# A change to a kernel

A Trainium2 kernel in raw Bass. Each change is traced through the code before it is run; then its result is given, and at the end why.

## The inputs

From the reference program:

~~~python
kernel_name = 'mk_lm_tower_d2_tok_ids1024_r4_09b19f'
~~~

The reference program's inputs, by name, type and shape:

~~~text
x: int32 [2, 1024]
L0_tok_W0: float32 [8000, 512]
L0_tok_W1: float32 [512, 256]
L0_attn_w_qkv: float32 [768, 256]
L0_attn_w_proj: float32 [256, 256]
L0_attn_b_proj: float32 [256]
L0_ffn_router_w: float32 [8, 256]
L0_ffn_router_b: float32 [8]
L0_ffn_gate_up_w: float32 [8, 512, 256]
L0_ffn_gate_up_b: float32 [8, 512]
L0_ffn_down_w: float32 [8, 256, 256]
L0_ffn_down_b: float32 [8, 256]
L1_attn_Wq: float32 [256, 256]
L1_attn_Wk: float32 [256, 256]
L1_attn_Wv: float32 [256, 256]
L1_attn_Wo: float32 [256, 256]
L1_ffn_w1: float32 [1024, 256]
L1_ffn_b1: float32 [1024]
L1_ffn_w2: float32 [256, 1024]
L1_ffn_b2: float32 [256]
~~~

## The kernel

This version passes the check below. Parts that the changes do not touch are left out, as marked.

~~~python
from contextlib import ExitStack
import concourse.bass as bass
from concourse import mybir
F32 = mybir.dt.float32
F32R = mybir.dt.float32r
BF16 = mybir.dt.bfloat16
I32 = mybir.dt.int32
U32 = mybir.dt.uint32
ALU = mybir.AluOpType
ACT = mybir.ActivationFunctionType
AX = mybir.AxisListType
P = 128
# ... lines 13 to 15 left out
def lm_tower(nc, ids, W0, w1_tok, wqkv0, wproj0, bproj0, router_w, router_b, expert_w, gate_up_b,
# ... lines 17 to 19 left out
    D = out.shape[1]
    B = 2
    TB = NT // B
    T = TB * P
    KT = KD // P
    KC = D // P
    H, HD = 16, 16
    G = H // 4
    NG = B * G
# ... lines 29 to 36 left out
    NC_ = T // 512
    NS = len(STRIPS)
    UNITS = [(m, heads) for m in range(NS) for heads in (((0, 1, 2, 3),) if STRIPS[m][2] <= 256 else ((0, 1), (2, 3)))]
    NU = len(UNITS)
    OF_STRIP = [[u for u in range(NU) if UNITS[u][0] == m] for m in range(NS)]
    LAST = {qc: max(m for m, s in enumerate(STRIPS) if s[0] == qc) for qc in range(QC)}
    scratch = nc.dram_tensor("qk_parts", (2, 2, 3, B * D, T), BF16, kind="Internal").ap()
    with ExitStack() as ctx:
# ... lines 45 to 54 left out
        h = sb("h", [P, NT, D])
        w1t_sb = sb("w1t_sb", [P, KT, D])
        wqkv_sb = [sb(f"wqkv_sb{n}", [P, KC, 3 * D]) for n in range(2)]
        wproj_sb = [sb(f"wproj_sb{n}", [P, KC, D]) for n in range(2)]
        bproj_sb = sb("bproj_sb", [P, D])
# ... lines 60 to 64 left out
        dnb_sb = sb("dnb_sb", [NE, D])
        w1T = [sb(f"w1T{n}", [P, KC, HC * P], F32R) for n in range(2)]
        w2T = [sb(f"w2T{n}", [P, HC, D], F32R) for n in range(2)]
        b1_sb = sb("b1_sb", [P, HC])
        b2_sb = sb("b2_sb", [P, D])
# ... lines 70 to 90 left out
        def embed_phase():
            with ExitStack() as scope:
                rows = sb("rows", [P, TB, KD], scope=scope)
                rowsT = sb("rowsT", [P, 2, KD], scope=scope)
                raw_w1 = sb("raw_w1", [P, HC, D], scope=scope)
                raw_w2 = sb("raw_w2", [P, KC, HC * P], scope=scope)
                sgn_w1 = sb("sgn_w1", [P, HC, D], scope=scope)
# ... lines 98 to 105 left out
                def _(sp):
                    sp.dma_start(ids_sb[:], ids).then_inc(w_in["ids"], 16)
                    sp.dma_start(w1t_sb[:], w1_tok).then_inc(w_in["tok"], 16)
                    sp.dma_start(raw_w1[:], w1).then_inc(w_in["mlp"], 16)
                    sp.dma_start(raw_w2[:], w2).then_inc(w_in["mlp"], 16)
                    sp.dma_start(wqkv_sb[0][:], wqkv0).then_inc(w_in["qkv0"], 16)
                    for dst, src in ((wqkv_sb[1], wqkv1), (wproj_sb[0], wproj0), (wproj_sb[1], wproj1),
                                     (rw_sb, router_w), (gub_sb, gate_up_b), (dnb_sb, down_b),
                                     (b1_sb, b1)):
                        sp.dma_start(dst[:], src).then_inc(w_in["rest"], 16)
                    for dst, src in ((bproj_sb, bproj0), (rb_sb, router_b), (b2_sb, b2)):
                        sp.dma_start(dst[:], src.to_broadcast((P, src.shape[1]))).then_inc(w_in["rest"], 16)
                @block.gpsimd
                def _(pool):
# ... lines 120 to 132 left out
                    for b in range(B):
                        for t in range(TB):
                            pool.wait_ge(rows_T, 1 + b * (t + 1))
                            nc.gpsimd.indirect_dma_start(
                                rows[:, t, :], None, W0,
                                bass.IndirectOffsetOnAxis(ap=idc[:, b * TB + t:b * TB + t + 1], axis=0),
# ... lines 139 to 144 left out
                def _(dve):
# ... lines 146 to 151 left out
                    nc.vector.tensor_scalar(tok_scale[:], idf[:], 0.0, float(D) ** 0.5, ALU.not_equal,
# ... lines 153 to 164 left out
                    nc.vector.tensor_scalar(alpha[:, 0:HC], alpha[:, 0:HC], 1.0 / D, None,
# ... lines 166 to 192 left out
                def _(pe):
                    pe.wait_ge(const_made, 1 + 9)
                    pe.wait_ge(w_in["tok"], 1 + 16)
                    with pe.Fori(0, B) as b:
                        for t in range(TB + 1):
# ... lines 198 to 204 left out
                            if t >= 1:
                                pe.wait_ge(rows_Tc, 1 + TB * b + t)
                                pe.wait_ge(h_ready, 1 + TB * b + max(t - 2, 0))
                                for k in range(KT):
                                    last = nc.tensor.matmul(ps[:, 2 + (t - 1) % 2, 0:D],
# ... lines 210 to 222 left out
                def _(act):
                    act.wait_ge(ids_ready, 1 + 1)
                    with act.Fori(0, B) as b:
                        for t in range(TB + 1):
# ... lines 227 to 231 left out
                            if t >= 1:
                                act.wait_ge(emb_done, 1 + TB * b + t)
                                plain(act)
                                nc.scalar.activation(h[:, b * TB + t - 1, :], ps[:, 2 + (t - 1) % 2, 0:D], ACT.Copy,
                                                     scale=tok_scale[:, bass.ds(b * TB + t - 1, 1)]).then_inc(h_ready, 1)
# ... lines 237 to 258 left out
        def ln_scalar(act, n, dst):
            for c in range(NC_):
                for k in range(KC):
                    act.wait_ge(xn_T, 1 + 4 * n + KC * c + k + 1)
                    plain(act)
                    nc.scalar.activation(dst(k, c), ps[:, KC * c + k, :], ACT.Copy).then_inc(xT_done, 1)
# ... lines 265 to 280 left out
        qk_out = [sem("qk_out0"), sem("qk_out1")]
        NF = 2 * KC * NC_
        SCALE = HD ** -0.5
        def qkv_phase(layer, v_all, stacks):
            with ExitStack() as scope:
                xn = sb(f"xn{layer}", [P, TB, D], scope=scope)
                xT = sb(f"xT{layer}", [P, B, KC, T], scope=scope)
                splits = sb(f"splits{layer}", [P, 2, 3, 512], BF16, scope=scope)
                rest = sb(f"rest{layer}", [P, 2, 512], scope=scope)
                block = scope.enter_context(nc.Block())
                def factor(u):
                    return SCALE if u < NF // 2 else 1.0
                n0, m0 = B * 2 * layer, B * layer
                @block.vector
                def _(dve):
                    for b in range(B):
                        ln_vector(dve, n0 + b, b, xn)
                    with dve.Fori(0, B) as b:
                        m = b + m0
                        for u in range(NF):
                            dve.wait_ge(qk_hi, 1 + NF * m + u + 1)
                            nc.vector.scalar_tensor_tensor(rest[:, u % 2, :], ps[:, 4 + u % 2, :], factor(u),
                                                           splits[:, u % 2, 0, :], ALU.mult,
                                                           ALU.subtract).then_inc(qk_r, 1)
                            dve.wait_ge(qk_r, 1 + NF * m + u + 1)
                            nc.vector.tensor_copy(splits[:, u % 2, 1, :], rest[:, u % 2, :]).then_inc(qk_mid, 1)
                            dve.wait_ge(qk_mid, 1 + NF * m + u + 1)
                            nc.vector.tensor_tensor(splits[:, u % 2, 2, :], rest[:, u % 2, :], splits[:, u % 2, 1, :],
                                                    ALU.subtract).then_inc(qk_lo, 1)
                @block.scalar
                def _(act):
                    def transposed(b):
                        ln_scalar(act, n0 + b, lambda k, c: xT[:, b, k, c * 512:(c + 1) * 512])
                    def qk_high(b):
                        m = m0 + b
                        for u in range(NF):
                            act.wait_ge(qk_ps, 1 + NF * m + u + 1)
                            act.wait_ge(qk_out[u % 2], 1 + 16 * (NF // 2 * m + u // 2))
                            nc.scalar.activation(splits[:, u % 2, 0, :], ps[:, 4 + u % 2, :], ACT.Copy,
                                                 scale=factor(u)).then_inc(qk_hi, 1)
                    def v_out(b):
                        for t in range(TB):
                            act.wait_ge(v_ps, 1 + TB * (m0 + b) + t + 1)
                            nc.scalar.activation(v_all[:, t, b * D:(b + 1) * D], ps[:, 6 + t % 2, 0:D],
                                                 ACT.Copy).then_inc(v_done, 1)
                    ln_deviation(act, n0)
                    transposed(0)
                    ln_deviation(act, n0 + 1)
                    qk_high(0)
                    transposed(1)
                    v_out(0)
                    qk_high(1)
                    v_out(1)
                @block.tensor
                def _(pe):
                    def qk(b):
                        m = m0 + b
                        pe.wait_ge(xT_done, 1 + 4 * (n0 + b + 1))
                        for u in range(NF):
                            qk, f, c = u // 4, u // 2 % 2, u % 2
                            pe.wait_ge(qk_r, 1 + max(NF * m + u - 1, 0))
                            for k in range(KC):
                                last = nc.tensor.matmul(ps[:, 4 + u % 2, :],
                                                        wqkv_sb[layer][:, k, qk * D + f * P:qk * D + (f + 1) * P],
                                                        xT[:, b, k, c * 512:(c + 1) * 512],
                                                        start=(k == 0), stop=(k == KC - 1))
                            last.then_inc(qk_ps, 1)
                    def v(b):
                        for t in range(TB):
                            pe.wait_ge(v_done, 1 + max(TB * (m0 + b) + t - 1, 0))
                            for k in range(KC):
                                last = nc.tensor.matmul(ps[:, 6 + t % 2, 0:D], xT[:, b, k, t * P:(t + 1) * P],
                                                        wqkv_sb[layer][:, k, 2 * D:3 * D],
                                                        start=(k == 0), stop=(k == KC - 1))
                            last.then_inc(v_ps, 1)
                    if layer == 0:
                        pe.wait_ge(w_in["qkv0"], 1 + 16)
                    else:
                        pe.wait_ge(w_in["rest"], 1 + 16 * 10)
                    ln_tensor(pe, n0, xn)
                    qk(0)
                    ln_tensor(pe, n0 + 1, xn)
                    v(0)
                    qk(1)
# ... lines 365 to 380 stand in the diff
                        pool.wait_ge(w_in["rest"], 1 + 16 * 10)
                        with pool.Fori(0, B) as b:
                            pool.wait_ge(xn_done, 1 + TB * (b + 1))
                            for t in range(TB):
                                nc.gpsimd.tensor_tensor(h[:, b * TB + t, :], h[:, b * TB + t, :], bproj_sb[:],
                                                        ALU.add).then_inc(res_bias, 1)
        stack_in = [[sem(f"stack_in{n}{i}") for i in range(3)] for n in range(2)]
        vg_made, vg_ready = sem("vg_made"), sem("vg_ready")
        pv_done, oT_done, o_ps, dsum_done, rden_done, attn_done = (
            sem(n) for n in ("pv_done", "oT_done", "o_ps", "dsum_done", "rden_done", "attn_done"))
        def load_stack(sp, layer, it, i, stacks):
            for qk, parts in ((0, Q_PARTS), (1, K_PARTS)):
                for r, part in enumerate(parts):
                    src = scratch[layer, qk, part, bass.ds(it * CW, CW), :]
                    sp.dma_start(stacks[r * HD:(r + 1) * HD, i, qk, :, :],
                                 src.rearrange("(j d) t -> d j t", d=HD)).then_inc(stack_in[layer][i], 16)
        def make_vg(pool, layer, vg):
            nc.gpsimd.memset(vg[:], 0.0).then_inc(vg_made, 1)
            pool.wait_ge(vg_made, 1 + 2 * layer + 1)
            nc.gpsimd.memset(vg[:, :, :, :, HD:HD + 1], 1.0).then_inc(vg_made, 1)
            pool.wait_ge(vg_made, 1 + 2 * layer + 2)
        def copy_values(it, i, vg, v_all):
            nc.gpsimd.tensor_copy(vg[:, i, :, :, 0:HD], v_all[:, :, bass.ds(it * CW, CW)].rearrange(
                "p t (j d) -> p t j d", j=4)).then_inc(vg_ready, 1)
        def place(u, j):
            m, heads = UNITS[u]
            col = heads.index(j) * (STRIPS[m][2] if len(heads) == 4 else 512)
            return col // 512, col % 512
        def filled(buf, u):
            m, heads = UNITS[u]
            cols = STRIPS[m][2]
            return buf[:, 0:2, 0:cols] if len(heads) == 2 else buf[:, 0:4 * cols // 512, :]
        def pe_scores(first_bank, u, stack, rows_):
            m, heads = UNITS[u]
            qc, i, cols = STRIPS[m]
            diag = i >= 4 * qc
            q0 = qc * 512 + 512 - cols
            for j in heads:
                bank, col = place(u, j)
                last = nc.tensor.matmul(ps[:, first_bank + bank, col:col + cols],
                                        stack[0:rows_, 1, j, i * P:(i + 1) * P], stack[0:rows_, 0, j, q0:q0 + cols],
                                        start=True, stop=not diag)
                if diag:
                    last = nc.tensor.matmul(ps[:, first_bank + bank, col:col + P], identb[:], mask_kq[:],
                                            start=False, stop=True)
            return last
        def ready_strip(u):
            return [m for m in range(NS) if u == OF_STRIP[m][-1]]
        def pe_values(pe, n, m, bank, vg, prob):
            qc, i, cols = STRIPS[m]
            if m == 0:
                pe.wait_ge(vg_ready, 1 + n + 1)
            if i == 0:
                pe.wait_ge(oT_done, 1 + QC * n + qc)
            for j in range(4):
                u = [u for u in OF_STRIP[m] if j in UNITS[u][1]][0]
                half, col = place(u, j)
                last = nc.tensor.matmul(ps[32 * j:32 * j + 32, bank, 512 - cols:512], vg[:, i, j, :],
                                        prob(u)[:, half, col:col + cols], start=(i == 0), stop=(m == LAST[qc]))
            last.then_inc(pv_done, 1)
        def act_sums(act, n, qc, bank, oT):
            act.wait_ge(pv_done, 1 + NS * n + LAST[qc] + 1)
            act.wait_ge(o_ps, 1 + QC * n + qc)
            nc.scalar.activation(oT[:], ps[:, bank, :], ACT.Copy).then_inc(oT_done, 1)
        def pe_token_major(pe, n, qc, bank, oT):
            pe.wait_ge(oT_done, 1 + QC * n + qc + 1)
            pe.wait_ge(attn_done, 1 + QC * n + qc)
            for i in range(4):
                last = nc.tensor.transpose(ps[:, bank, i * P:(i + 1) * P], oT[:, i * P:(i + 1) * P], ident[:])
            last.then_inc(o_ps, 1)
        def dve_norm(dve, layer, n, it, qc, bank, dsum, rden, attn):
            o = ps[:, bank, :].rearrange("p (i j c) -> p i j c", i=4, j=4)
            dve.wait_ge(o_ps, 1 + QC * n + qc + 1)
            nc.vector.tensor_scalar(dsum[:], o[:, :, :, HD], 1e-9 if layer == 0 else 0.0, None,
                                    ALU.add).then_inc(dsum_done, 1)
            dve.wait_ge(dsum_done, 1 + QC * n + qc + 1)
            nc.vector.reciprocal(rden[:], dsum[:]).then_inc(rden_done, 1)
            dve.wait_ge(rden_done, 1 + QC * n + qc + 1)
            nc.vector.tensor_tensor(
                attn[:, qc * 4:qc * 4 + 4, bass.ds(it * CW, CW)].rearrange("p i (j d) -> p i j d", j=4), o[:, :, :, 0:HD],
                rden[:].rearrange("p i (j o) -> p i j o", o=1).to_broadcast((P, 4, 4, HD)),
                ALU.mult).then_inc(attn_done, 1)
        def turn(step, lag, after):
            return [qc for qc in range(QC) if step == OF_STRIP[LAST[qc]][-1] + lag + after]
        def reach(n):
            return 1 + (max(n, 0) if isinstance(n, int) else n)
        def values_used(n, u, size):
            if u >= size:
                return NS * n + UNITS[u - size][0] + 1
            return 0 if isinstance(n, int) and n == 0 else NS * (n - 1) + UNITS[u - size + NU][0] + 1
        def over_groups(eng, per, tail, step):
            def rest(it, rnd, i, last):
                for s in range(tail, NU):
                    step(it, rnd, i, s)
                for s in range(tail):
                    if not last:
                        step(it + 1, rnd + (i + 1) // per, (i + 1) % per, s)
                    step(it, rnd, i, NU + s)
            for s in range(tail):
                step(0, 0, 0, s)
            rounds = (NG - 2) // per
            with eng.Fori(0, rounds) as rnd:
                for i in range(per):
                    rest(per * rnd + i, rnd, i, False)
            for it in range(per * rounds, NG):
                rest(it, it // per, it % per, it == NG - 1)
        sc_ps, cap_done, e_done, ln_done, mx_done = (
            sem(n) for n in ("sc_ps", "cap_done", "e_done", "ln_done", "mx_done"))
        sq_done = {e: sem(f"sq_{e}") for e in ("pool", "dve", "act")}
        SQ = ["pool" for u in range(NU)]
        def count(flags, u=NU - 1):
            return sum(1 for x in flags[:u + 1] if x)
        def softplus_attention(v_all, stacks, attn):
            LAG, NP = 7, 10
            TAIL = NP + 1
            with ExitStack() as scope:
                probs = sb("soft_probs", [P, NP, 2, 512], scope=scope)
                soft = sb("soft", [P, 3, 2, 512], scope=scope)
                vg = sb("vg0", [P, 3, TB, 4, 32], scope=scope)
                oT = sb("oT0", [P, 512], scope=scope)
                dsum = sb("dsum0", [P, 4, 4], scope=scope)
                rden = sb("rden0", [P, 4, 4], scope=scope)
                block = scope.enter_context(nc.Block())
                def ring(i, u):
                    return (NU * i + u) % 3
                def sc(i, u):
# ... lines 507 to 515 stand in the diff
                    def step(it, rnd, i, s):
                        if s == 0:
                            pe.wait_ge(stack_in[0][i], 1 + 16 * 12 * (rnd + 1))
                        if s < NU:
                            pe.wait_ge(mx_done, reach(NU * it + s - 2))
                            pe_scores(2 * ring(i, s), s, stacks[:, i], KR).then_inc(sc_ps, 1)
                        v = s - LAG
                        for m in ready_strip(v):
                            for e in ("pool", "dve", "act"):
                                if e in [SQ[u] for u in OF_STRIP[m]]:
                                    own = [x == e for x in SQ]
                                    pe.wait_ge(sq_done[e], 1 + count(own) * it + count(own, v))
                            pe_values(pe, it, m, 6, vg[:, i], lambda u: probs[:, u % NP])
                        for qc in turn(s, LAG, 2):
                            pe_token_major(pe, it, qc, 7, oT)
                    over_groups(pe, 3, TAIL, step)
                @block.scalar
                def _(act):
                    act.preload_act_table_set("natural_log_exp_and_others")
                    def step(it, rnd, i, s):
                        if s < NU:
                            x = filled(soft[:, ring(i, s)], s)
                            act.wait_ge(cap_done, 1 + NU * it + s + 1)
                            nc.scalar.activation(x, x, ACT.Exp).then_inc(e_done, 1)
                            act.wait_ge(e_done, 1 + NU * it + s + 1)
                            nc.scalar.activation(x, x, ACT.Ln, bias=1.0).then_inc(ln_done, 1)
                        v = s - 4
                        if 0 <= v < NU and SQ[v] == "act":
                            pr = filled(probs[:, v % NP], v)
                            act.wait_ge(mx_done, 1 + NU * it + v + 1)
                            nc.scalar.activation(pr, pr, ACT.Square).then_inc(sq_done["act"], 1)
                        for qc in turn(s, LAG, 0):
                            act_sums(act, it, qc, 6, oT)
                    over_groups(act, 3, TAIL, step)
                @block.vector
                def _(dve):
                    def step(it, rnd, i, s):
                        if s < NU:
                            dve.wait_ge(sc_ps, 1 + NU * it + s + 1)
                            nc.vector.tensor_scalar(filled(soft[:, ring(i, s)], s), sc(i, s), CAP, None,
                                                    ALU.min).then_inc(cap_done, 1)
                        v = s - 1
                        if 0 <= v < NU:
                            pr = filled(probs[:, v % NP], v)
                            x = filled(soft[:, ring(i, v)], v)
                            dve.wait_ge(ln_done, 1 + NU * it + v + 1)
                            dve.wait_ge(pv_done, 1 + values_used(it, v, NP))
                            nc.vector.tensor_tensor(pr, sc(i, v), x, ALU.max).then_inc(mx_done, 1)
                            if SQ[v] == "dve":
                                dve.wait_ge(mx_done, 1 + NU * it + v + 1)
                                nc.vector.tensor_tensor(pr, pr, pr, ALU.mult).then_inc(sq_done["dve"], 1)
                        for qc in turn(s, LAG, 3):
                            dve_norm(dve, 0, it, it, qc, 7, dsum, rden, attn)
                    over_groups(dve, 3, TAIL, step)
                @block.gpsimd
                def _(pool):
                    make_vg(pool, 0, vg)
                    for i in range(2):
                        copy_values(i, i, vg, v_all)
                    def step(it, rnd, i, s):
                        if s < NU and SQ[s] == "pool":
                            pr = filled(probs[:, s % NP], s)
                            pool.wait_ge(mx_done, 1 + NU * it + s + 1)
                            nc.gpsimd.tensor_tensor(pr, pr, pr, ALU.mult).then_inc(sq_done["pool"], 1)
                        if s == TAIL and not (isinstance(it, int) and it >= NG - 2):
                            pool.wait_ge(pv_done, 1 + NS * it)
                            copy_values(it + 2, (i + 2) % 3, vg, v_all)
                    over_groups(pool, 3, TAIL, step)
        at_ps, at_done, proj_ps, proj_done = sem("at_ps"), sem("at_done"), sem("proj_ps"), sem("proj_done")
        def proj_phase(layer, attn):
            with ExitStack() as scope:
                attnT = sb(f"attnT{layer}", [P, 2, KC, 512], scope=scope)
                block = scope.enter_context(nc.Block())
                NQ = NT // 4
                @block.tensor
                def _(pe):
                    for n in range(NQ + 1):
                        if n < NQ:
                            for k in range(KC):
                                pe.wait_ge(at_done, 1 + KC * (NQ * layer + max(n - 1, 0)))
                                for i in range(4):
                                    b, t = n * 4 // TB, n * 4 % TB + i
                                    src = attn[:, t, b * D + k * P:b * D + (k + 1) * P]
                                    last = nc.tensor.transpose(ps[:, KC * (n % 2) + k, i * P:(i + 1) * P], src, ident[:])
                                last.then_inc(at_ps, 1)
                        if n >= 1:
                            pe.wait_ge(at_done, 1 + KC * (NQ * layer + n))
                            for i in range(4):
                                t = (n - 1) * 4 + i
                                pe.wait_ge(proj_done, 1 + NT * layer + max(t - 3, 0))
                                for k in range(KC):
                                    last = nc.tensor.matmul(ps[:, 4 + t % 4, 0:D],
                                                            attnT[:, (n - 1) % 2, k, i * P:(i + 1) * P],
                                                            wproj_sb[layer][:, k, :], start=(k == 0), stop=(k == KC - 1))
                                last.then_inc(proj_ps, 1)
                @block.scalar
                def _(act):
                    for n in range(NQ):
                        for k in range(KC):
                            act.wait_ge(at_ps, 1 + KC * (NQ * layer + n) + k + 1)
                            act.wait_ge(proj_ps, 1 + NT * layer + 4 * max(n - 1, 0))
# ... lines 617 to 619 left out
                def _(dve):
                    for t in range(NT):
                        dve.wait_ge(proj_ps, 1 + NT * layer + t + 1)
                        nc.vector.tensor_tensor(h[:, t, :], h[:, t, :], ps[:, 4 + t % 4, 0:D],
# ... lines 624 to 635 left out
        WC = GUC + 2 * D
        def products(dst, lhs, rhs, n_k, stop=True):
            terms = [(k, a, b) for k in range(n_k) for a, b in ((0, 0), (1, 0), (0, 1))]
            for n, (k, a, b) in enumerate(terms):
                last = nc.tensor.matmul(dst, lhs(a, k), rhs(b, k), start=(n == 0), stop=(n == len(terms) - 1))
            return last
        def over_experts(eng, hidden, down, split):
# ... lines 643 to 651 left out
            with eng.Fori(0, NE // 2 - 1) as rnd:
# ... lines 653 to 658 left out
        def experts_phase():
            with ExitStack() as scope:
                xn = sb("ffn_xn", [P, TB, D], scope=scope)
# ... lines 662 to 685 left out
                def _(sp):
                    for e in range(2):
                        sp.dma_start(raw[:, e, :], expert_w[e, :, :]).then_inc(ew_in[e], 16)
                    with sp.Fori(0, NE // 2 - 1) as rnd:
                        for par in range(2):
                            sp.wait_ge(wl_done, 1 + 2 * rnd + par + 1)
                            sp.dma_start(raw[:, par, :], expert_w[2 * rnd + par + 2, :, :]).then_inc(ew_in[par], 16)
# ... lines 693 to 708 left out
                def _(dve):
                    with dve.Fori(0, B) as b:
                        ln_vector(dve, b + B, b, xn)
                        ln_low_parts(dve, b + B, lambda k, c: x_hl[0][:, k, bass.ds(b * T + c * 512, 512)],
                                     lambda k, c: x_hl[1][:, k, bass.ds(b * T + c * 512, 512)])
# ... lines 714 to 760 left out
                    def down(e, par, c):
                        for t in range(4):
                            tile = 4 * c + t
                            dve.wait_ge(dn_ps, 1 + 4 * (NCH * e + c) + t + 1)
                            nc.vector.scalar_tensor_tensor(h[:, tile, :], ps[:, 4 + t, 0:D],
                                                           cw[:, tile, e:e + 1] if isinstance(e, int) else
                                                           cw[:, tile, bass.ds(e, 1)],
# ... lines 768 to 776 left out
                def _(act):
                    with act.Fori(0, B) as b:
                        ln_deviation(act, b + B)
                        ln_scalar(act, b + B, lambda k, c: x_hl[0][:, k, bass.ds(b * T + c * 512, 512)])
# ... lines 781 to 810 left out
                def _(pe):
                    with pe.Fori(0, B) as b:
                        pe.wait_ge(xlo_done, 1 + 4 * b)
                        ln_tensor(pe, b + B, xn)
                    pe.wait_ge(xlo_done, 1 + 8)
                    pe.wait_ge(rw_split, 1 + 2)
                    for n in range(NCH + 1):
                        if n < NCH:
                            pe.wait_ge(rT_done, 1 + max(n - 2, 0))
                            products(ps[0:NE, 4 + n % 3, :], lambda x, k: rw_hl[x][:, k, :],
                                     lambda x, k: x_hl[x][:, k, n * 512:(n + 1) * 512], KC).then_inc(rT_ps, 1)
                        if n >= 1:
                            pe.wait_ge(rT_done, 1 + n)
                            for t in range(4 * n - 4, 4 * n):
                                last = nc.tensor.transpose(ps[:, 7, t * NE:(t + 1) * NE],
                                                           rT[:, n - 1, t % 4 * P:(t % 4 + 1) * P], ident[0:NE, 0:NE])
                            last.then_inc(r_ps, 1)
                    def hidden(e, par, c):
                        if c == 0:
                            pe.wait_ge(wh_done, 1 + e + 1)
                            pe.wait_ge(wl_done, 1 + e + 1)
                        for hc in range(2):
                            pe.wait_ge(g_done, reach(2 * (NCH * e + c) + hc - 1))
                            for gu in range(2):
                                f = gu * 2 * P + hc * P
                                last = products(ps[:, 2 * hc + gu, :], lambda x, k: guw[x][:, par, k, f:f + P],
                                                lambda x, k: x_hl[x][:, k, c * 512:(c + 1) * 512], KC)
                            last.then_inc(gu_ps, 1)
                    def down(e, par, c):
                        pe.wait_ge(al_done, 1 + 2 * (NCH * e + c) + 2)
                        for t in range(4):
                            pe.wait_ge(dn_done, 1 + 4 * (NCH * e + c) + t + 1)
                            products(ps[:, 4 + t, 0:D], lambda x, k: a_hl[x][:, c % 2, k, t * P:(t + 1) * P],
                                     lambda x, k: dnw[x][:, par, k, :], 2).then_inc(dn_ps, 1)
                    hidden(0, 0, 0)
                    pe.wait_ge(cw_done, 1 + 1)
                    for n in range(NCH):
                        for t in range(4):
                            last = nc.tensor.transpose(ps[0:NE, 4 + n, t * P:(t + 1) * P], cw[:, 4 * n + t, :], ident[:])
                        last.then_inc(cwT_ps, 1)
                    for w in range(NT // 2):
                        pe.wait_ge(cwT_done, 1 + (NCH if w < 4 else w // 2 + 1))
                        pe.wait_ge(db_done, 1 + max(w - 3, 0))
                        for t in range(2):
                            last = nc.tensor.matmul(ps[:, 4 + w % 4, t * D:(t + 1) * D],
                                                    cwT[:, w // 2, (2 * (w % 2) + t) * P:(2 * (w % 2) + t + 1) * P],
                                                    dnb_sb[:], start=True, stop=True)
                        last.then_inc(db_ps, 1)
                    pe.wait_ge(db_done, 1 + NT // 2)
                    pe.sem_inc(dn_done, 4)
                    over_experts(pe, hidden, down, nothing)
        MAXES = [(j, t, k0, min(512, (t + 1) * P - k0)) for n in range(TB // 2) for j in range(4)
                 for t in (n, TB - 1 - n) for k0 in range(0, (t + 1) * P, 512)]
        NM = len(MAXES)
        M_END = 14
        def maxes_after(u):
            return range(NM * min(u, M_END) // M_END, NM * min(u + 1, M_END) // M_END)
        am_ps, am_done, am_all, mT_ps, m_step, m_out = (
            sem(n) for n in ("am_ps", "am_done", "am_all", "mT_ps", "m_step", "m_out"))
        sb_ps, p_done, ones_done = sem("sb_ps"), sem("p_done"), sem("ones_done")
        def softmax_attention(v_all, stacks, attn):
            LAG, NP = 8, 10
            MAX_BANKS = (4, 5, 7)
            TAIL = NP + 1
            with ExitStack() as scope:
                probs = sb("probs", [P, NP, 2, 512], scope=scope)
                vg = sb("vg1", [P, 3, TB, 4, 32], scope=scope)
                oT = sb("oT1", [P, 512], scope=scope)
                dsum = sb("dsum1", [P, 4, 4], scope=scope)
                rden = sb("rden1", [P, 4, 4], scope=scope)
                mx1 = sb("mx1", [P, 4, TB], scope=scope)
                mx2 = sb("mx2", [P, 4, TB], scope=scope)
                m_rest = sb("m_rest", [4 * TB, P], scope=scope)
                m_parts = sb("m_parts", [4 * TB, 3, P], BF16, scope=scope)
                block = scope.enter_context(nc.Block())
                def last(it):
                    return isinstance(it, int) and it == NG - 1
                @block.sync
                def _(sp):
                    def send_maxima(n, i):
                        sp.wait_ge(m_step, 1 + 4 * (n + 1))
# ... lines 892 to 900 stand in the diff
                        if it + 3 < NG:
                            sp.wait_ge(sb_ps, 1 + NU * (it + 1))
                            load_stack(sp, 1, it + 3, it % 3, stacks)
                @block.tensor
                def _(pe):
                    def maxes(n, i, units):
                        for w in units:
                            j, t, k0, keys = MAXES[w]
                            diag = k0 + keys == (t + 1) * P
                            if w == 0 and not (isinstance(n, int) and n == 0):
                                pe.wait_ge(m_step, 1 + 4 * (n - 1) + 2)
                            pe.wait_ge(am_done, reach(NM * n + w - 2))
                            bank = MAX_BANKS[w % 3]
                            scores = nc.tensor.matmul(ps[:, bank, 0:keys], stacks[0:KR, i, 0, j, t * P:(t + 1) * P],
                                                      stacks[0:KR, i, 1, j, k0:k0 + keys], start=True, stop=not diag)
                            if diag:
                                scores = nc.tensor.matmul(ps[:, bank, keys - P:keys], identb[:], mask_qk[:],
                                                          start=False, stop=True)
                            scores.then_inc(am_ps, 1)
                    def max_rows(n):
                        pe.wait_ge(am_all, 1 + n + 1)
                        nc.tensor.transpose(ps[0:4 * TB, MAX_BANKS[0], 0:P], mx1[:].rearrange("p j t -> p (j t)"),
                                            ident[:]).then_inc(mT_ps, 1)
                    pe.wait_ge(stack_in[1][0], 1 + 16 * 12)
                    maxes(0, 0, range(NM))
                    max_rows(0)
                    def step(it, rnd, i, s):
                        n = NG + it
                        if s == 0:
                            pe.wait_ge(m_out, 1 + 48 * (it + 1))
                        for qc in turn(s, LAG, 1):
                            pe_token_major(pe, n, qc, 6, oT)
                        if s < NU:
                            pe.wait_ge(p_done, reach(NU * it + s - 1))
                            pe_scores(2 * (s % 2), s, stacks[:, i], KR + 3).then_inc(sb_ps, 1)
                            if not last(it):
                                if s == 0:
                                    pe.wait_ge(stack_in[1][(i + 1) % 3], 1 + 16 * 12 * (rnd + (i + 1) // 3 + 1))
                                maxes(it + 1, (i + 1) % 3, maxes_after(s))
                        v = s - LAG
                        for m in ready_strip(v):
                            pe.wait_ge(p_done, 1 + NU * it + v + 1)
                            if STRIPS[m][1] == 0:
                                pe.wait_ge(attn_done, 1 + QC * n + STRIPS[m][0])
                            pe_values(pe, n, m, 6, vg[:, i], lambda u: probs[:, u % NP])
                        if s == M_END + 1 and not last(it):
                            max_rows(it + 1)
                    over_groups(pe, 3, TAIL, step)
                @block.scalar
                def _(act):
                    def step(it, rnd, i, s):
                        n = NG + it
                        if s < NU:
                            act.wait_ge(sb_ps, 1 + NU * it + s + 1)
                            act.wait_ge(pv_done, 1 + values_used(n, s, NP))
                            nc.scalar.activation(filled(probs[:, s % NP], s),
                                                 filled(ps[:, 2 * (s % 2):2 * (s % 2) + 2, :], s),
                                                 ACT.Exp).then_inc(p_done, 1)
                        for qc in turn(s, LAG, 0):
                            act_sums(act, n, qc, 6, oT)
                    over_groups(act, 1, TAIL, step)
                @block.vector
                def _(dve):
                    def maxes(n, units):
                        for w in units:
                            j, t, k0, keys = MAXES[w]
                            dve.wait_ge(am_ps, 1 + NM * n + w + 1)
                            if w == 0:
                                dve.wait_ge(mT_ps, 1 + n)
                            dst = (mx2 if k0 else mx1)[:, j, t:t + 1]
                            nc.vector.reduce_max(dst, ps[:, MAX_BANKS[w % 3], 0:keys], AX.X).then_inc(am_done, 1)
                    def join(n):
                        dve.wait_ge(am_done, 1 + NM * (n + 1))
                        nc.vector.tensor_tensor(mx1[:, :, 4:TB], mx1[:, :, 4:TB], mx2[:, :, 4:TB],
                                                ALU.max).then_inc(am_all, 1)
                    def parts(n):
                        dve.wait_ge(mT_ps, 1 + n + 1)
                        dve.wait_ge(m_out, 1 + 48 * n)
                        src = ps[0:4 * TB, MAX_BANKS[0], 0:P]
                        nc.vector.tensor_scalar(m_parts[:, 0, :], src, -1.0, None, ALU.mult).then_inc(m_step, 1)
# ... lines 981 to 991 left out
                    def step(it, rnd, i, s):
                        n = NG + it
                        if s < NU and not last(it):
# ... lines 995 to 1003 left out
                def _(pool):
                    nc.gpsimd.memset(stacks[KR:KR + 3, :, 1, :, :], 1.0).then_inc(ones_done, 1)
                    pool.wait_ge(ones_done, 1 + 1)
                    make_vg(pool, 1, vg)
                    for it in range(NG):
                        pool.wait_ge(pv_done, 1 + NS * (NG + max(it - 2, 0)))
# ... lines 1010 to 1013 left out
        def mlp_phase():
            with ExitStack() as scope:
                xn = sb("mlp_xn", [P, TB, D], scope=scope)
# ... lines 1017 to 1021 left out
                def _(dve):
                    with dve.Fori(0, B) as b:
                        ln_vector(dve, b + 3 * B, b, xn)
                        dve.wait_ge(hid_ps, 1 + HC * NC_ * b)
                        ln_low_parts(dve, b + 3 * B, lambda k, c: x_hl[0][:, k, c * 512:(c + 1) * 512],
                                     lambda k, c: x_hl[1][:, k, c * 512:(c + 1) * 512])
                        for c in range(NC_ + 1):
# ... lines 1029 to 1035 left out
                            if c >= 1:
                                for t in range(4):
# ... lines 1038 to 1040 left out
                                    nc.vector.tensor_tensor(h[:, w, :], h[:, w, :], ps[:, 6 + t % 2, 0:D],
                                                            ALU.add).then_inc(mo_done, 1)
                @block.gpsimd
                def _(pool):
                    with pool.Fori(0, B) as b:
                        pool.wait_ge(xn_done, 1 + TB * (b + 3 * B + 1))
# ... lines 1047 to 1050 left out
                def _(act):
                    with act.Fori(0, B) as b:
                        act.wait_ge(hid_ps, 1 + HC * NC_ * b)
                        ln_deviation(act, b + 3 * B)
                        ln_scalar(act, b + 3 * B, lambda k, c: x_hl[0][:, k, c * 512:(c + 1) * 512])
# ... lines 1056 to 1066 left out
                def _(pe):
                    with pe.Fori(0, B) as b:
                        pe.wait_ge(xlo_done, 1 + 4 * (b + B))
                        pe.wait_ge(hid_f, 1 + HC * NC_ * b)
                        ln_tensor(pe, b + 3 * B, xn)
                        pe.wait_ge(xlo_done, 1 + 4 * (b + B + 1))
                        for c in range(NC_ + 1):
# ... lines 1074 to 1078 left out
                            if c >= 1:
                                pe.wait_ge(hid_lo, 1 + (b * NC_ + c) * HC)
                                for t in range(4):
                                    pe.wait_ge(mo_done, 1 + b * TB + max(4 * (c - 1) + t - 1, 0))
                                    products(ps[:, 6 + t % 2, 0:D], lambda x, f: hT[x][:, c - 1, f, t * P:(t + 1) * P],
                                             lambda x, f: w2T[x][:, f, :], HC).then_inc(mo_ps, 1)
                @block.sync
                def _(sp):
                    with sp.Fori(0, NT) as w:
                        sp.wait_ge(mo_done, 1 + w + 1)
                        sp.dma_start(out[bass.ds(w * P, P), :], h[:, w, :]).then_inc(stored, 16)
                    sp.wait_ge(stored, 1 + 16 * NT)
        with nc.Block() as block:
            @block.sync
            def _(sp):
                for s in semaphores[0::5]:
                    sp.sem_inc(s, 1)
# ... lines 1096 to 1112 left out
        for layer in range(2):
            with ExitStack() as scope:
                v_all = attn = sb(f"v_attn{layer}", [P, TB, B * D], scope=scope)
                stacks = sb(f"stacks{layer}", [P, 3, 2, 4, T], BF16, scope=scope)
                qkv_phase(layer, v_all, stacks)
                if layer == 0:
                    softplus_attention(v_all, stacks, attn)
                else:
                    softmax_attention(v_all, stacks, attn)
                proj_phase(layer, attn)
            if layer == 0:
# ... lines 1124 to 1126 left out
def kernel(**inputs):
# ... lines 1128 to 1131 left out
    D = 256
# ... lines 1133 to 1139 left out
    dn = a["L0_ffn_down_w"].transpose(0, 2, 1).reshape(8, 2, P, D).transpose(0, 2, 1, 3).reshape(8, P, 512)
# ... lines 1141 to 1165 left out
    out = nc.dram_tensor("out", (tokens, D), F32, kind="ExternalOutput").ap()
    lm_tower(nc, *args, out)
    r = run_bass_kernel_spmd(nc, [{f"in_{k}": v for k, v in arrays.items()}], core_ids=[0])
    return r.results[0]["out"].reshape(*a["x"].shape, D)
~~~

## The check

Each version is built for the chip and then run in the instruction-level simulator with its race detector on. The run must end, and the outputs must be finite and agree with the reference within bounds. A version can fail by a data race, a semaphore race, a deadlock, NaN or inf, wrong values, a read of memory that it has not written, or a refusal by the build. The simulator fills memory that was never written with NaN and refuses most reads of bytes that still belong to an earlier tile.

## Change 1, to the kernel above

~~~diff
--- before.py
+++ after.py
@@ -365,16 +365,19 @@
                     v(1)
                 @block.sync
                 def _(sp):
-                    with sp.Fori(0, B) as b:
-                        m = b + m0
+                    for b in range(B):
+                        m = m0 + b
                         for u in range(NF):
                             qk, f, c = u // 4, u // 2 % 2, u % 2
                             sp.wait_ge(qk_lo, 1 + NF * m + u + 1)
-                            dst = scratch[layer, qk, :, bass.ds(b * D + f * P, P), c * 512:(c + 1) * 512]
+                            dst = scratch[layer, qk, :, b * D + f * P:b * D + (f + 1) * P, c * 512:(c + 1) * 512]
                             sp.dma_start(dst.rearrange("r p t -> p r t"),
                                          splits[:, u % 2, :, :]).then_inc(qk_out[u % 2], 16)
-                    for x in range(2):
-                        sp.wait_ge(qk_out[x], 1 + 16 * NF // 2 * B * (layer + 1))
+                        for x in range(2):
+                            sp.wait_ge(qk_out[x], 1 + 16 * NF // 2 * (m + 1))
+                        if b == 0:
+                            for it in range(3):
+                                load_stack(sp, layer, it, it, stacks)
                 if layer == 0:
                     @block.gpsimd
                     def _(pool):
@@ -507,9 +510,8 @@
                     return filled(ps[:, 2 * ring(i, u):2 * ring(i, u) + 2, :], u)
                 @block.sync
                 def _(sp):
-                    for it in range(NG):
-                        if it >= 3:
-                            sp.wait_ge(sc_ps, 1 + NU * (it - 2))
+                    for it in range(3, NG):
+                        sp.wait_ge(sc_ps, 1 + NU * (it - 2))
                         load_stack(sp, 0, it, it % 3, stacks)
                 @block.tensor
                 def _(pe):
@@ -892,9 +894,6 @@
                         for x in range(3):
                             sp.dma_start(stacks[KR + x:KR + x + 1, i, 0, :, :].rearrange("o j (t q) -> o (j t) q", q=P),
                                          m_parts[:, x, :]).then_inc(m_out, 16)
-                    sp.wait_ge(ones_done, 1 + 1)
-                    for i in range(3):
-                        load_stack(sp, 1, i, i, stacks)
                     send_maxima(0, 0)
                     for it in range(NG - 1):
                         send_maxima(it + 1, (it + 1) % 3)
~~~

### Trace

1. Hunks in order.
 - Hunk 1 (qkv_phase, sync): `Fori` becomes a Python loop and `scratch` slices become static. The `qk_out` waits move inside the loop. After b == 0, `load_stack` for it = 0, 1, 2 writes `stacks` and increments `stack_in[layer][it]`.
 - Hunk 2 (softplus, sync): the loop starts at it = 3, and the first three loads are gone.
 - Hunk 3 (softmax, sync): the three first loads and `sp.wait_ge(ones_done, 1 + 1)` are gone.

2. Numbers. `stack_in` is awaited at 16 * 12 per group, so there are 12 DMAs per load, six parts each for Q and K. Rows of HD = 16 give KR = 96. The MLP transpose layout and `T` halves (`NC_ + 1` loops, `m0 + b`, `qk, f, c = u // 4, u // 2 % 2, u % 2`) match NF = 2*2*2 = 8, so T = 1024 and TB = 8. CW is four heads, 64 columns.

3. Are the static slices equal to the dynamic ones? For b = 0, f = 1: rows 128 to 255. For b = 1, f = 1: 256 + 128 = 384 to 511. `bass.ds(b * D + f * P, P)` gave the same rows. With m = m0 + b, layer 0 gives m = 0, 1 and layer 1 gives m = 2, 3, so the `qk_lo` waits run 1 + 8m + u + 1 as before. Equal.

4. Does the early load read scratch rows that have landed? Loads for it = 0, 1, 2 take rows 0-63, 64-127 and 128-191 of `scratch[layer, qk, part]`. All lie below 256, so only b = 0 writes them. Each `qk_out[x]` receives 4 stores of 16 per b. The wait is 1 + 16*8//2*(m+1): 65 for m = 0, 129 for m = 1, 193 for m = 2, 257 for m = 3. Every store up to that b is counted, so the full total means all of them landed, which the Trainium skill's DMA page requires before a dependent DMA is issued. The later b = 1 stores touch rows 256 to 511, disjoint from the reads.

5. Can the added waits inside the loop hang? At b = 0, sync stops until its own stores complete, with nothing else needed. ScalarE's `qk_high(1)` waits for `qk_out[u % 2]` at 1 + 16*(4*m + u//2), which is 65 for m = 1, u = 0, already met. No engine needed by those stores waits for sync's later b = 1 work. No cycle.

6. Names: `load_stack` and `stack_in` are defined after `def qkv_phase`, but the call happens in the final layer loop, when both closures are bound. `stacks` is already an argument of qkv_phase and is allocated before it is called. Its rows 0 to 95 are separate from `xn`, `xT`, `splits`, `rest`, all allocated while `stacks` is live. No SBUF is added.

7. Layer 0 consumer: PE waits `stack_in[0][i]` at 1 + 192*(rnd + 1) before `pe_scores`. For it = 0, 1, 2 that is 193 on each of three semaphores, supplied by the early loads. Group 3 loads slot 0 after `sc_ps` reaches 1 + NU, meaning the last score matmul of group 0 is done and hence its first load landed. The b = 1 group stacks (it >= 4) read rows from 256, covered by the 129 wait at the end of qkv_phase. Closed.

8. Layer 1 loads: slots 0 to 2 arrive during qkv_phase. PE waits `stack_in[1][0]` at 193 before `maxes(0, 0, ...)`, and 193 on slot 1 at it = 0, s = 0. `maxes` reads `stacks[0:KR, ...]`, rows 0 to 95 only. Closed for these rows.

9. What did the removed `sp.wait_ge(ones_done, 1 + 1)` order? The pool does `nc.gpsimd.memset(stacks[KR:KR + 3, :, 1, :, :], 1.0).then_inc(ones_done, 1)` in the softmax block: rows 96 to 98, all three slots, K side. The reader is `pe_scores(2 * (s % 2), s, stacks[:, i], KR + 3)`, whose stationary operand is `stack[0:rows_, 1, j, i * P:(i + 1) * P]` with rows_ = 99. So PE reads the memset rows. Which chain orders them?

10. Before the change: memset, `ones_done`, sync wait, load, `stack_in[1][0]`, PE. After it: the loads precede the softmax block, so `stack_in` carries nothing about the pool. PE's first `pe_scores` at it = 0, s = 0 follows these waits: `stack_in[1][0]` >= 193, `am_done` (DVE), `am_all` (DVE), `m_out` >= 49, and `p_done` >= 1. `m_out` comes from sync's `send_maxima(0, 0)`, which waits for `m_step` from DVE. Those DMAs write rows 96 to 98 of side 0, not side 1.

11. Does another path reach the pool? `vg_ready` is later than `ones_done` on the pool, but PE waits for it in `pe_values` at m == 0, which needs v = s - 8, at least eight steps after the first score. ScalarE waits on `sb_ps`, `pv_done` and, in `act_sums`, `o_ps`. Printed DVE lines wait on `am_ps`, `mT_ps`, `am_done`, `m_out`. Some DVE lines (981-991, 995-1003) are left out; nothing printed shows them waiting on the pool. The pool's own `pool.wait_ge(ones_done, 1 + 1)` orders only itself.

12. Does a block boundary help? The memset is inside the same block as the scores, so the boundary before it comes too early and the one after too late. The memset covers 3*4*1024 = 12288 elements per partition, and the 48 maxes matmuls with their reductions probably take longer, so the values would probably be right in time. That is timing, not an order; the Trainium skill's overview calls engines independent apart from semaphores, and unsynced access a real hazard.

13. Weighing: address arithmetic, scratch ordering, slot reuse and semaphore totals all close. The one open pair is GpSimd's write of `stacks[96:99, :, 1]` against TensorE's first reads of those rows in `softmax_attention`, with no remaining chain. A NaN or unwritten read would need the memset to be late, which is unlikely; the race detector should report the unordered pair first.

Verdict before the run: it fails with a data race (chance of passing: 7 in 100).

### Result

The version failed with a data race.

~~~text
RaceCondition: Single-core race (core 0)
READ(stacks1) without proper synchronization with prior op WRITE(stacks1) which is Pool instruction #289, but this READ is only synchronized with Pool instructions through #288.
Prior Instruction I-10934 :  PL Memset out=[dt.bfloat16@stacks1_set+2363392:[[24576, 3], [8192, 3], [1, 4096]]] mode=Const constant=16256  update:S[ones_done]++1
Current Instruction I-8207 :  PE Matmult wait:S[p_done]>=1 out=[dt.float32@ps_set:[[4096, 128], [1, 512]]] in=[dt.bfloat16@stacks1_set:[[24576, 99], [1, 512]], dt.bfloat16@stacks1_set+4096:[[24576, 99], [1, 128]]] start_tensor_calc=True stop_tensor_calc=False tile_size=(128, 128) tile_position=(0, 0) 
~~~

## Trying a fix

Steps 9 to 11 already found it: Pool's Memset of 1.0, updating `ones_done` (instruction #289), writes `stacks1` from element 2363392 = 96 * 24576 + 4096. PE's first score, waiting `p_done` >= 1, reads 99 partitions at +4096. The removed `ones_done` wait was the only order.

~~~diff
--- before.py
+++ after.py
@@ -924,4 +924,5 @@
                     maxes(0, 0, range(NM))
                     max_rows(0)
+                    pe.wait_ge(ones_done, 1 + 1)
                     def step(it, rnd, i, s):
                         n = NG + it
~~~

TensorE now waits for the memset itself before any `pe_scores` with `KR + 3` rows; the single memset covers all three slots, so one wait serves every group. The count reaches 2 from its start of 1, and Pool waits for nothing ahead of the memset in this block, so no cycle arises. The early loads stay. The remaining risk is a second fault hidden later in layer 1, such as loads in flight across a block's end. Chance of passing: 91 in 100.

The patched version passed the check.

The run confirms that one TensorE wait on `ones_done` closes the pair, and that all three early loads of both layers pass with it; the patched version was not run on a chip. The patch cures the fault and gives up no part of the change. TensorE waits once, before its first `pe_scores`, after its first maxima. No other printed place needs mending. The hunks passed together, so none is proven alone.

## Why change 1 failed

The deciding rule, from the Trainium skill's architecture page, is that engines synchronise only through semaphores and that unsynced access is a real hazard. Before the change the order ran memset, `ones_done`, sync, `load_stack`, `stack_in[1][0]`, TensorE, so a load's semaphore also vouched for rows that the load does not write. A chip has no order here either, though timing may usually hide it (not run).

The trace in hindsight. Steps 9 to 11 decided it.

Step 12 is false in "48 maxes matmuls". `MAXES` has 4 * 4 * 3 = 48 entries, but 32 of them are diagonal and add a mask matmul, giving 80. The finding does not depend on it.

Step 11 left DVE lines unseen. The message settles that doubt, since the read was synchronised with Pool only through #288. Step 2's KR = 96 is confirmed by the offset and the 99-row operand. The early scratch reads of steps 4 and 7 are supported for groups 0, 1 and 2, all of which the patched version still loads after b == 0.

To carry over. When a wait is deleted, as here with loads that move to an earlier block, list every access that it ordered through any later semaphore of that engine, including readers of rows that the loads themselves do not write, and see that each still has an order.
